# A change to a kernel

A Trainium2 kernel in Tile for eight cores. Each change is traced through the code before it is run; then its result is given, and at the end why.

## The inputs

From the reference program:

~~~python
kernel_name = 'mk_early_fusion_d1_tok_img512_r4_da41ed'
~~~

The reference program's inputs, by name, type and shape, before any split over the cores:

~~~text
x: bfloat16 [128, 3, 176, 208]
txt: bfloat16 [128, 32, 128]
L0_tok_W: bfloat16 [128, 768]
L0_tok_b: bfloat16 [128]
L0_tok_cls_token: bfloat16 [1, 1, 128]
L0_tok_pos_emb: bfloat16 [1, 144, 1]
L0_attn_We1: bfloat16 [128, 256]
L0_attn_be1: bfloat16 [256]
L0_attn_We2: bfloat16 [256, 128]
L0_attn_be2: bfloat16 [128]
L0_attn_Wk1: bfloat16 [128, 256]
L0_attn_bk1: bfloat16 [256]
L0_attn_Wk2: bfloat16 [256, 128]
L0_attn_bk2: bfloat16 [128]
L0_ffn_Wr: bfloat16 [128, 8]
L0_ffn_W1: bfloat16 [8, 128, 512]
L0_ffn_b1: bfloat16 [8, 512]
L0_ffn_W2: bfloat16 [8, 512, 128]
L0_ffn_b2: bfloat16 [8, 128]
~~~

## The kernel

This version passes the check below. Lines that stand in the diff are not repeated here, as marked.

~~~python
from concourse import mybir, bass
from concourse.libnrt import PhysicalAddress, logical_to_physical_core_id
from concourse.kernels.custom_comms.operand import remote_transfer, DstId, get_peer_info
BF = mybir.dt.bfloat16
F32 = mybir.dt.float32
FP = mybir.dt.float16
U32 = mybir.dt.uint32
ALU = mybir.AluOpType
ACTF = mybir.ActivationFunctionType
AX = mybir.AxisListType
GROUPS = [list(range(8))]
NB = 16
NP = 8
T = 176
H = 88
E = 8
J = 24
NT = 15
ROUNDS = 5
NEMB = 5
ORDER = [16, 12, 0, 8, 13, 9, 5, 1, 14, 10, 6, 2, 15, 7, 11, 3, 4]
SKEW = 4
CAP = 1024
def input_shard_spec():
    a = ("core_a", "core_b", "hbm")
    return {"x": (a, None, None, None), "txt": (a, None, None)}
def row_tiles(g):
    k, rho = divmod(g, 2)
    return (4 * k, 4 * k + 3) if rho == 0 else (4 * k + 1, 4 * k + 2)
def kernel(tc, ins, outs):
    nc = tc.nc
    x, txt, out = ins["x"], ins["txt"], outs[0]
    W, bias, cls, pos = (ins["L0_tok_" + n] for n in ("W", "b", "cls_token", "pos_emb"))
    We1, be1, We2, be2, Wk1, bk1, Wk2, bk2 = (
        ins["L0_attn_" + n] for n in ("We1", "be1", "We2", "be2", "Wk1", "bk1", "Wk2", "bk2"))
    Wr, W1, b1, W2, b2 = (ins["L0_ffn_" + n] for n in ("Wr", "W1", "b1", "W2", "b2"))
    PSUM = bass.MemoryType.PSUM
    pid = nc.partition_id()
    mm = nc.tensor.matmul
    import contextlib
    es = contextlib.ExitStack()
    with es:
        cp = es.enter_context(tc.tile_pool(name="const", bufs=1))
        ctile = lambda name, shape, dt: cp.tile(shape, dt, name=name)
        h2 = [ctile(f"h2_{k}", [H, 4, 128], F32) for k in range(NP)]
        xn2 = [ctile(f"xn2_{k}", [H, 4, 128], FP) for k in range(NP)]
        epsc = ctile("epsc", [128, 1], F32)
        nc.vector.memset(epsc[:], 1e-5)
        nc.scalar.preload_act_table_set("natural_log_exp_and_others")
        identF = ctile("identF", [128, 128], F32)
        nc.gpsimd.memset(identF[:], 0.0)
        nc.gpsimd.affine_select(out=identF[:], in_=identF[:], pattern=[[-1, 128]],
                                compare_op=ALU.not_equal, fill=1.0, base=0, channel_multiplier=1)
        identB = ctile("identB", [128, 128], BF)
        nc.vector.tensor_copy(out=identB[:], in_=identF[:])
        identH = ctile("identH", [128, 128], FP)
        nc.vector.tensor_copy(out=identH[:], in_=identF[:])
# ... lines 58 to 63 stand in the diff
        nc.vector.memset(onesF[:], 1.0)
        aux = ctile("aux", [67, NP, 128], BF)
        nc.vector.memset(aux[64:67], 1.0)
        sel = ctile("sel", [67, 2, T], BF)
        nc.gpsimd.memset(sel[:], 0.0)
        nc.gpsimd.memset(sel[64:67, :, 0:144], 1.0)
        nc.gpsimd.affine_select(out=sel[0:64, :, 144:176], in_=sel[0:64, :, 144:176], pattern=[[-32, 2], [-1, 32]],
                                compare_op=ALU.not_equal, fill=1.0, base=0, channel_multiplier=1)
        nc.gpsimd.affine_select(out=sel[64:67, :, 0:144], in_=sel[64:67, :, 0:144], pattern=[[0, 2], [1, 144]],
                                compare_op=ALU.is_ge, fill=0.0, base=-1, channel_multiplier=1000)
        nc.gpsimd.affine_select(out=sel[64:67, :, 0:144], in_=sel[64:67, :, 0:144], pattern=[[0, 2], [-1, 144]],
                                compare_op=ALU.is_ge, fill=0.0, base=1000, channel_multiplier=-1000)
        def wload(name, shape, dt, src, q):
# ... lines 77 to 89 stand in the diff
                for bb in range(2):
                    for c in range(3):
                        src = x[2 * k + bb, c].rearrange("(pw p1) w -> p1 pw w", p1=16)
                        nc.sync.dma_start(out=t[c * 16:c * 16 + 16, bb].rearrange("p (a w) -> p a w", w=208), in_=src)
                tf = t.rearrange("p b w -> p (b w)")
# ... lines 95 to 100 stand in the diff
            nc.gpsimd.dma_start(out=sel[66:67, :, 0:144],
                                in_=pos[0:1, :, 0].unsqueeze(1).broadcast_to([1, 2, 144]))
            We1s = wload("We1s", [128, 256], BF, We1[:, :], nc.scalar)
            Wk1s = wload("Wk1s", [128, 256], BF, Wk1[:, :], nc.scalar)
            We2s = wload("We2s", [128, 2, 128], BF, We2.rearrange("(p c) d -> p c d", c=2), nc.scalar)
            Wk2s = wload("Wk2s", [128, 2, 128], BF, Wk2.rearrange("(p c) d -> p c d", c=2), nc.scalar)
            bvec = ctile("bvec", [128, 6], BF)
            nc.vector.memset(bvec[:], 0.0)
            nc.gpsimd.dma_start(out=bvec[:, 0:2], in_=be1[:].rearrange("(p c) -> p c", c=2))
            nc.gpsimd.dma_start(out=bvec[:, 2:4], in_=bk1[:].rearrange("(p c) -> p c", c=2))
            nc.gpsimd.dma_start(out=bvec[0:64, 4:6], in_=bk2[:].rearrange("(c p) -> p c", c=2))
            bv = ctile("bv", [128, 6], F32)
            nc.vector.tensor_copy(out=bv[:], in_=bvec[:])
            be2s = ctile("be2s", [128, 128], BF)
            nc.vector.memset(be2s[:], 0.0)
            nc.gpsimd.dma_start(out=be2s[0:1], in_=be2[:].unsqueeze(0))
            one0 = ctile("one0", [128, H], BF)
            nc.vector.memset(one0[:], 0.0)
            nc.vector.memset(one0[0:1], 1.0)
            WkP = ctile("WkP", [128, 2, 2, 128], BF)
            nc.vector.memset(WkP[:], 0.0)
            nc.vector.tensor_copy(out=WkP[:, :, :, 0:64], in_=Wk2s.rearrange("p c (q d) -> p c q d", q=2))
            Wrs = wload("Wrs", [128, E], BF, Wr[:, :], nc.gpsimd)
            WrG = ctile("WrG", [128, 16, 128], BF)
            nc.gpsimd.memset(WrG[:], 0.0)
            WrGf = WrG.rearrange("p g m -> p (g m)")
            for e in range(E):
                n = 15 * 129 + 1
                nc.gpsimd.tensor_copy(out=WrGf[:, e * 16:e * 16 + n:129],
                                      in_=Wrs[:, e:e + 1].broadcast_to([128, 16]))
            wps = pmm.tile([96, 8, 128], BF, name="mm")
            Wv = Wsb.rearrange("d (p1 s j c) -> d s j c p1", p1=16, s=2, j=8, c=3)
            Wp = ctile("Wp", [128, 8, 2, 3, 16], BF)
            nc.vector.tensor_copy(out=Wp[:, :, 0], in_=Wv[:, 0])
            nc.scalar.activation(out=Wp[:, :, 1], in_=Wv[:, 1], func=ACTF.Copy)
            for j2 in range(8):
                nc.tensor.transpose(wps[:, j2], Wp[:, j2].rearrange("d s c p -> d (s c p)"), identB[:])
            nc.vector.tensor_copy(out=Wt[:], in_=wps[:])
            embs_bufs = []
            for i in range(NEMB):
# ... lines 141 to 158 stand in the diff
                Xv = Xk.rearrange("p b (n s) -> p b n s", s=16)
                for j2 in range(8):
                    mm(hT[:, :, 1:144], lhsT=Wt[:, j2], rhs=Xv[:, :, :, j2], start=False, stop=(j2 == 7))
                hTs = wp.tile([128, 2, 2, H], F32, name="hTs")
                nc.scalar.activation(out=hTs.rearrange("p b j t -> p b t j"), in_=hT.rearrange("p b (t j) -> p b t j", j=2), func=ACTF.Copy)
                yield
# ... lines 165 to 175 stand in the diff
                    nc.vector.bn_aggr(out=mv[:, i], in_=st[:, i])
                yield
                rs, nm = rstd_of(mv)
                yield
                xn = wp.tile([H, 4, 128], FP, name="xn")
                for i in range(4):
                    nc.gpsimd.tensor_scalar(out=xn[:, i], in0=hb[:, i], scalar1=rs[:, i:i + 1], scalar2=nm[:, i:i + 1],
                                            op0=ALU.mult, op1=ALU.add)
                yield
                xTp = pmm.tile([128, 4, H], FP, name="mm")
                for i in range(4):
                    nc.tensor.transpose(xTp[:, i], xn[:, i], identH[0:H, 0:H])
                xT = wp.tile([128, 4, H], FP, name="xT")
                nc.scalar.activation(out=xT[:], in_=xTp[:], func=ACTF.Copy)
# ... lines 190 to 196 stand in the diff
                        mm(hp[:], lhsT=w[:, c::2], rhs=xT[:], start=True, stop=True)
                        if nm_ == "k" and c == 0:
                            nc.vector.tensor_scalar(out=hs[:, c], in0=hp[:], scalar1=bv[:, col + c:col + c + 1], scalar2=0.0,
                                                    op0=ALU.add, op1=ALU.max)
                        else:
                            nc.scalar.activation(out=hs[:, c], in_=hp[:], func=ACTF.Relu, bias=bv[:, col + c:col + c + 1])
                mlp1("k", Wk1s, 2)
                yield
                mlp1("e", We1s, 0)
                kq = []
                for q in range(2):
# ... lines 208 to 214 stand in the diff
                        nc.scalar.activation(out=ks[:], in_=kp[:], func=ACTF.Identity, bias=bv[:, 4 + q:5 + q])
                    kq.append(ks)
                Ks, Qs = kq
                yield
                ep = pmm.tile([H, 4, 128], F32, name="mm")
                mm(ep[:], lhsT=one0[:], rhs=be2s[:].unsqueeze(1).broadcast_to([128, 4, 128]), start=True, stop=False)
                for i in range(4):
                    for c in range(2):
                        mm(ep[:, i], lhsT=hid["e"][:, c, i], rhs=We2s[:, c], start=False, stop=(i == 3 and c == 1))
                em = embs_bufs[k % NEMB]
                nc.scalar.activation(out=em[:, :, 0:128], in_=ep[:], func=ACTF.Copy)
                scs = []
                for bb in range(2):
                    sc = pmm.tile([H, 2, T], F32, name="mm")
                    scs.append(sc)
                    for jq in range(2):
# ... lines 231 to 237 stand in the diff
                for bb in range(2):
                    mx = mxs[bb]
                    dg = wp.tile([H, 2, H], BF, name=f"dg{bb}")
                    dgs.append(dg)
                    for jq in range(2):
                        nc.gpsimd.tensor_scalar(out=dg[:, jq], in0=identB[0:H, 0:H], scalar1=mx[:, jq:jq + 1], scalar2=-1.0,
                                                op0=ALU.mult, op1=ALU.mult)
                yield
                ATs = []
                for bb in range(2):
                    sT = pmm.tile([H, 2, T], F32, name="mm")
                    for jk in range(2):
                        mm(sT[:, jk], lhsT=Ks[:, 2 * bb + jk], rhs=Qs[:, 2 * bb:2 * bb + 2], start=True, stop=False)
                        mm(sT[:, jk], lhsT=ones[0:H, 0:H], rhs=dgs[bb][:], start=False, stop=True)
                    AT = wp.tile([H, 2, T], FP, name=f"AT{bb}")
                    nc.scalar.activation(out=AT[:], in_=sT[:], func=ACTF.Exp)
                    ATs.append(AT)
                yield
                for bb in range(2):
                    AT = ATs[bb]
                    ot = pmm.tile([H, 2, 129], F32, name="mm")
# ... lines 259 to 272 stand in the diff
                    nc.vector.bn_aggr(out=mv[:, i], in_=st[:, i])
                yield
                rs, nm = rstd_of(mv)
                yield
                for i in range(4):
                    if i < 3:
                        nc.gpsimd.tensor_scalar(out=xn2[k][:, i], in0=h2[k][:, i], scalar1=rs[:, i:i + 1], scalar2=nm[:, i:i + 1],
                                                op0=ALU.mult, op1=ALU.add)
                    else:
                        nc.vector.tensor_scalar(out=xn2[k][:, i], in0=h2[k][:, i], scalar1=mv[:, i, 0:1], scalar2=rs[:, i:i + 1],
                                                op0=ALU.subtract, op1=ALU.mult)
                yield
                x2p = pmm.tile([128, 4, H], FP, name="mm")
                for i in range(4):
                    nc.tensor.transpose(x2p[:, i], xn2[k][:, i], identH[0:H, 0:H])
# ... lines 288 to 310 stand in the diff
            with tc.manual_schedule(engines={EN.PE, EN.Activation, EN.DVE, EN.Pool}):
                while live or started < NP:
# ... lines 313 to 517 stand in the diff
~~~

## The check

Each version is built for the chip and then run in the instruction-level simulator with its race detector on. The run must end, and the outputs must be finite and agree with the reference within bounds. A version can fail by a data race, a semaphore race, a deadlock, NaN or inf, wrong values, a read of memory that it has not written, or a refusal by the build. The simulator fills memory that was never written with NaN and refuses most reads of bytes that still belong to an earlier tile. Tile gives a tile its slot at its first write; tiles of one tag take their slots in the order in which the code first writes them, while other ready work may be reordered; a deadlock over slots is found when the kernel is built.

## Change 1, to the kernel above

~~~diff
--- before.py
+++ after.py
@@ -58,6 +58,27 @@
         Wsb = ctile("Wsb", [128, 768], BF)
         nc.scalar.dma_start(out=Wsb[:], in_=W[:, :])
         Wt = ctile("Wt", [96, 8, 128], BF)
+        pcol = ctile("pcol", [128, 2], F32)
+        nc.gpsimd.iota(pcol[:], pattern=[[H, 2]], base=0, channel_multiplier=1, allow_small_or_imprecise_dtypes=True)
+        m_e = ctile("m_e", [128, E], F32)
+        nc.gpsimd.memset(m_e[:], 1.0)
+        nc.gpsimd.affine_select(out=m_e[:], in_=m_e[:], pattern=[[-16, E]], compare_op=ALU.is_ge, fill=0.0, base=0, channel_multiplier=1)
+        nc.gpsimd.affine_select(out=m_e[:], in_=m_e[:], pattern=[[16, E]], compare_op=ALU.is_ge, fill=0.0, base=15, channel_multiplier=-1)
+        m_g = ctile("m_g", [128, 16], F32)
+        nc.vector.tensor_reduce(out=m_g[:], in_=identF.rearrange("p (e g) -> p g e", e=E), axis=AX.X, op=ALU.add)
+        m_eb = ctile("m_eb", [128, E], BF)
+        nc.vector.tensor_copy(out=m_eb[:], in_=m_e[:])
+        m_gb = ctile("m_gb", [128, 16], BF)
+        nc.vector.tensor_copy(out=m_gb[:], in_=m_g[:])
+        iot = ctile("iot", [96, T], F32)
+        nc.gpsimd.iota(iot[:], pattern=[[1, T]], base=0, channel_multiplier=0, allow_small_or_imprecise_dtypes=True)
+        iob = ctile("iob", [96, T], BF)
+        nc.vector.tensor_copy(out=iob[:], in_=iot[:])
+        fi = ctile("fi", [128, NT], F32)
+        nc.gpsimd.iota(fi[:], pattern=[[1, NT]], base=1, channel_multiplier=0, allow_small_or_imprecise_dtypes=True)
+        frac = ctile("frac", [128, ROUNDS, NT], F32)
+        for r in range(ROUNDS):
+            nc.vector.tensor_scalar(out=frac[:, r], in0=fi[:], scalar1=float(NT + 1) ** -(r + 1), scalar2=None, op0=ALU.mult)
         ones = ctile("ones", [128, 128], BF)
         nc.vector.memset(ones[:], 1.0)
         onesF = ctile("onesF", [128, 128], F32)
@@ -77,13 +98,21 @@
             t = ctile(name, shape, dt)
             q.dma_start(out=t[:], in_=src)
             return t
-        W1s = W2s = b1s = b2b = b2s = None
+        fp_ = es.enter_context(tc.tile_pool(name="ffn", bufs=1))
+        ftile = lambda name, shape, dt: fp_.tile(shape, dt, name=name)
+        W1s = ctile("W1s", [128, E, 512], BF)
+        W2s = ctile("W2s", [128, E, 4, 128], BF)
+        b1b = ctile("b1b", [128, E, 4], BF)
+        b2b = ctile("b2b", [E, 128], BF)
+        b2s = ctile("b2s", [128, E], F32)
+        pmm = es.enter_context(tc.tile_pool(name="pmm", bufs=7, space=PSUM))
+        plg = es.enter_context(tc.tile_pool(name="plg", bufs=1, space=PSUM))
         ab = contextlib.ExitStack()
         with ab:
-            xp = ab.enter_context(tc.tile_pool(name="xp", bufs=4))
-            wp = ab.enter_context(tc.tile_pool(name="wp", bufs=5))
-            pmm = ab.enter_context(tc.tile_pool(name="pmm", bufs=7, space=PSUM))
-            plg = ab.enter_context(tc.tile_pool(name="plg", bufs=1, space=PSUM))
+            wp = ab.enter_context(tc.tile_pool(name="wp", bufs=2))
+            w3 = ab.enter_context(tc.tile_pool(name="w3", bufs=3))
+            w5 = ab.enter_context(tc.tile_pool(name="w5", bufs=4))
+            xp = ab.enter_context(tc.tile_pool(name="xp", bufs=3))
             X = {}
             def load_x(k):
                 t = xp.tile([96, 2, 2288], BF, name="X")
@@ -95,6 +124,7 @@
                 nc.sync.dma_start(out=tf[48:96, 0:4568], in_=tf[0:48, 8:4576])
                 X[k] = t
             load_x(0)
+            load_x(1)
             nc.gpsimd.dma_start(out=aux[0:64], in_=txt.rearrange("(k b) t d -> (b t) k d", b=2))
             nc.gpsimd.dma_start(out=aux[64:65], in_=bias[:].unsqueeze(0).unsqueeze(0).broadcast_to([1, NP, 128]))
             nc.gpsimd.dma_start(out=aux[65:66], in_=cls[0:1].broadcast_to([1, NP, 128]))
@@ -141,18 +171,18 @@
                 t = ctile(f"embs{i}", [H, 4, 129], FP)
                 nc.vector.memset(t[:, :, 128:129], 1.0)
                 embs_bufs.append(t)
-            LG = plg.tile([128, T], F32, name="LG")
+            LG = {}
             def rstd_of(mv):
-                ln = wp.tile([H, 4], F32, name="ln")
+                ln = w5.tile([H, 4], F32, name="ln")
                 nc.scalar.activation(out=ln[:], in_=mv[:, :, 1], func=ACTF.Ln, bias=epsc[0:H])
-                rs = wp.tile([H, 4], F32, name="rs")
+                rs = w5.tile([H, 4], F32, name="rs")
                 nc.scalar.activation(out=rs[:], in_=ln[:], func=ACTF.Exp, scale=-0.5)
-                nm = wp.tile([H, 4], F32, name="nm")
+                nm = w5.tile([H, 4], F32, name="nm")
                 nc.vector.scalar_tensor_tensor(out=nm[:], in0=mv[:, :, 0], scalar=-1.0, in1=rs[:], op0=ALU.mult, op1=ALU.mult)
                 return rs, nm
             def pair(k):
-                if k + 1 < NP:
-                    load_x(k + 1)
+                if k + 2 < NP:
+                    load_x(k + 2)
                 Xk = X.pop(k)
                 hT = pmm.tile([128, 2, T], F32, name="mm")
                 mm(hT[:], lhsT=aux[:, k], rhs=sel[:], start=True, stop=False)
@@ -165,11 +195,11 @@
                 h = pmm.tile([H, 4, 128], F32, name="mm")
                 for i in range(4):
                     nc.tensor.transpose(h[:, i], hTs[:, i // 2, i % 2], identF[:])
-                hb = wp.tile([H, 4, 128], F32, name="hb")
+                hb = w5.tile([H, 4, 128], F32, name="hb")
                 nc.scalar.activation(out=hb[:], in_=h[:], func=ACTF.Copy)
                 yield
-                st = wp.tile([H, 4, 6], F32, name="st")
-                mv = wp.tile([H, 4, 2], F32, name="mv")
+                st = w5.tile([H, 4, 6], F32, name="st")
+                mv = w5.tile([H, 4, 2], F32, name="mv")
                 for i in range(4):
                     nc.vector.bn_stats(out=st[:, i], in_=hb[:, i])
                 for i in range(4):
@@ -190,7 +220,7 @@
                 yield
                 hid = {}
                 def mlp1(nm_, w, col):
-                    hs = wp.tile([128, 2, 4, H], FP, name="hid" + nm_)
+                    hs = w3.tile([128, 2, 4, H], FP, name="hid" + nm_)
                     hid[nm_] = hs
                     for c in range(2):
                         hp = pmm.tile([128, 4, H], F32, name="mm")
@@ -208,7 +238,7 @@
                     kp = pmm.tile([128, 4, H], F32, name="mm")
                     for c in range(2):
                         mm(kp[:], lhsT=WkP[:, c, q], rhs=hid["k"][:, c], start=(c == 0), stop=(c == 1))
-                    ks = wp.tile([128, 4, H], FP, name=f"kq{q}")
+                    ks = w3.tile([128, 4, H], FP, name=f"kq{q}")
                     if q == 0:
                         nc.vector.tensor_scalar(out=ks[:], in0=kp[:], scalar1=bv[:, 4 + q:5 + q], scalar2=None, op0=ALU.add)
                     else:
@@ -231,7 +261,7 @@
                         mm(sc[:, jq], lhsT=Qs[:, 2 * bb + jq], rhs=Ks[:, 2 * bb:2 * bb + 2], start=True, stop=True)
                 dgs, mxs = [], []
                 for bb in range(2):
-                    mx = wp.tile([H, 2], F32, name=f"mx{bb}")
+                    mx = w5.tile([H, 2], F32, name=f"mx{bb}")
                     nc.vector.reduce_max(out=mx[:], in_=scs[bb][:], axis=AX.X)
                     mxs.append(mx)
                 yield
@@ -259,14 +289,14 @@
                     for jq in range(2):
                         for jk in range(2):
                             mm(ot[:, jq], lhsT=AT[:, jk, jq * H:(jq + 1) * H], rhs=em[:, 2 * bb + jk], start=(jk == 0), stop=(jk == 1))
-                    rc = wp.tile([H, 2], F32, name=f"rc{bb}")
+                    rc = w5.tile([H, 2], F32, name=f"rc{bb}")
                     nc.vector.reciprocal(out=rc[:], in_=ot[:, :, 128])
                     for jq in range(2):
                         nc.vector.scalar_tensor_tensor(out=h2[k][:, 2 * bb + jq], in0=ot[:, jq, 0:128], scalar=rc[:, jq:jq + 1],
                                                        in1=hb[:, 2 * bb + jq], op0=ALU.mult, op1=ALU.add)
                 yield
-                st = wp.tile([H, 4, 6], F32, name="st2")
-                mv = wp.tile([H, 4, 2], F32, name="mv2")
+                st = w5.tile([H, 4, 6], F32, name="st2")
+                mv = w5.tile([H, 4, 2], F32, name="mv2")
                 for i in range(4):
                     nc.vector.bn_stats(out=st[:, i], in_=h2[k][:, i])
                 for i in range(4):
@@ -288,23 +318,62 @@
                 x2T = wp.tile([128, 4, H], FP, name="x2T")
                 nc.scalar.activation(out=x2T[:], in_=x2p[:], func=ACTF.Copy)
                 yield
+                if k % 4 == 0:
+                    LG[k // 4] = plg.tile([128, T], F32, name="LG")
                 for rho in range(2):
                     g = 2 * k + rho
                     rhs = x2T[:, 0:4:3] if rho == 0 else x2T[:, 1:3]
-                    mm(LG[:], lhsT=WrG[:, g], rhs=rhs, start=(g == 0), stop=(g == 15))
+                    mm(LG[k // 4][:], lhsT=WrG[:, g], rhs=rhs, start=(g % 8 == 0), stop=(g % 8 == 7))
             def load_ffn():
-                nonlocal W1s, W2s, b1s, b2b, b2s
-                W1s = ctile("W1s", [128, E, 512], BF)
                 nc.sync.dma_start(out=W1s[:], in_=W1.rearrange("e d f -> d e f"))
-                W2s = ctile("W2s", [128, E, 4, 128], BF)
                 nc.sync.dma_start(out=W2s[:], in_=W2.rearrange("e (p c) d -> p e c d", c=4))
-                b1b = ctile("b1b", [128, E, 4], BF)
                 nc.sync.dma_start(out=b1b[:], in_=b1.rearrange("e (p c) -> p e c", c=4))
-                b1s = ctile("b1s", [128, E, 4], F32)
-                nc.vector.tensor_copy(out=b1s[:], in_=b1b[:])
-                b2b = ctile("b2b", [E, 128], BF)
                 nc.sync.dma_start(out=b2b[:], in_=b2[:, :])
-                b2s = ctile("b2s", [128, E], F32)
+            cand = {}
+            def candidates(half):
+                cd = cand[half] = {}
+                cur = cd["L"] = ftile(f"L{half}", [128, T], F32)
+                nc.vector.tensor_copy(out=cur[:], in_=LG[half][:])
+                V = cd["V"] = ftile(f"V{half}", [128, J], F32)
+                I = ftile(f"I{half}", [128, J], U32)
+                for r in range(J // 8):
+                    vs = V[:, 8 * r:8 * r + 8]
+                    nc.vector.max(out=vs, in_=cur[:])
+                    nc.vector.max_index(out=I[:, 8 * r:8 * r + 8], in_max=vs, in_values=cur[:])
+                    if r + 1 < J // 8:
+                        nxt = ftile(f"Lr{half}{r}", [128, T], F32)
+                        nc.vector.match_replace(out=nxt[:], in_to_replace=vs, in_values=cur[:], imm_value=-3.0e38)
+                        cur = nxt
+                        yield
+                idxb = cd["idx"] = ftile(f"idxb{half}", [128, J], BF)
+                nc.vector.tensor_copy(out=idxb[:], in_=I[:])
+                scratch = nc.dram_tensor(f"idx_scratch{half}", [128, J], BF)
+                nc.sync.dma_start(out=scratch[:, :], in_=idxb[:])
+                idxrep = ftile("idxrep", [H, E, 8 * J], BF)
+                nc.sync.dma_start(out=idxrep[:], in_=scratch.rearrange("(e g) j -> e (g j)", e=E)[:, half * 8 * J:(half + 1) * 8 * J]
+                                  .unsqueeze(0).broadcast_to([H, E, 8 * J]))
+                for _ in range(4):
+                    yield
+                P = []
+                for sx in range(2):
+                    p = ftile(f"P{sx}", [H, E, 8, J], BF)
+                    nc.vector.tensor_scalar(out=p.rearrange("p e g j -> p (e g j)"), in0=idxrep.rearrange("p e n -> p (e n)"),
+                                            scalar1=pcol[0:H, sx:sx + 1], scalar2=None, op0=ALU.is_equal)
+                    P.append(p)
+                    yield
+                XE = cd["XE"] = ftile(f"XE{half}", [128, E, 8, J], FP)
+                for g2 in range(4):
+                    gp = pmm.tile([128, 2, E, J], F32, name="mm")
+                    for gg in range(2):
+                        g = half * 8 + 2 * g2 + gg
+                        for sx, i in enumerate(row_tiles(g)):
+                            mm(gp[:, gg], lhsT=xn2[i // 4][:, i % 4], rhs=P[sx][:, :, 2 * g2 + gg], start=(sx == 0), stop=(sx == 1))
+                    o = XE[:, :, 2 * g2:2 * g2 + 2].rearrange("p e g j -> p g e j")
+                    if g2 % 2:
+                        nc.scalar.activation(out=o, in_=gp[:], func=ACTF.Copy)
+                    else:
+                        nc.vector.tensor_copy(out=o, in_=gp[:])
+                    yield
             live = []
             tick, started = 0, 0
             EN = mybir.EngineType
@@ -313,205 +382,180 @@
                     if started < NP and tick % SKEW == 0:
                         live.append([pair(started), 0])
                         started += 1
-                        if started == 5:
+                        if started == 6:
                             load_ffn()
-                    for one in sorted(live, key=lambda o: ORDER.index(o[1])):
+                    if tick == 3 * SKEW + 17:
+                        live.append([candidates(0), 100])
+                    for one in sorted(live, key=lambda o: ORDER.index(o[1]) if o[1] < 100 else o[1]):
                         one[1] += 1
                         if next(one[0], "end") == "end":
                             live.remove(one)
                     tick += 1
-            L = ctile("L", [128, T], F32)
-            nc.vector.tensor_copy(out=L[:], in_=LG[:])
-        fp_ = es.enter_context(tc.tile_pool(name="ffn", bufs=1))
-        ftile = lambda name, shape, dt: fp_.tile(shape, dt, name=name)
-        V = ctile("V", [128, J + 2], F32)
-        I = ctile("I", [128, J], U32)
-        cur = L
-        for r in range(J // 8):
-            vs = V[:, 8 * r:8 * r + 8]
-            nc.vector.max(out=vs, in_=cur[:])
-            nc.vector.max_index(out=I[:, 8 * r:8 * r + 8], in_max=vs, in_values=cur[:])
-            if r + 1 < J // 8:
-                nxt = ctile(f"Lr{r}", [128, T], F32)
-                nc.vector.match_replace(out=nxt[:], in_to_replace=vs, in_values=cur[:], imm_value=-3.0e38)
-                cur = nxt
-        nrm = ctile("nrm", [128, 1], F32)
-        nc.vector.tensor_scalar(out=nrm[:], in0=V[:, 0:1], scalar1=-1.0, scalar2=None, op0=ALU.mult)
-        Wl = ctile("Wl", [128, J], F32)
-        nc.scalar.activation(out=Wl[:], in_=V[:, 0:J], func=ACTF.Exp, bias=nrm[:])
-        dump = ctile("dump", [128, T], F32)
+            for _ in candidates(1):
+                pass
+        sp = es.enter_context(tc.tile_pool(name="sp", bufs=2))
+        L = ftile("L", [128, T], F32)
+        nc.vector.tensor_tensor(out=L[:], in0=cand[0]["L"][:], in1=cand[1]["L"][:], op=ALU.add)
+        nrm = ftile("nrm", [128, 1], F32)
+        nc.vector.tensor_reduce(out=nrm[:], in_=L[:], axis=AX.X, op=ALU.max, negate=True)
+        V = ftile("V", [128, J + 1], F32)
+        dump = ftile("dump", [128, T], F32)
         nc.scalar.activation(out=dump[:], in_=L[:], func=ACTF.Exp, bias=nrm[:], accum_out=V[:, J:J + 1])
-        nc.vector.memset(V[:, J + 1:J + 2], 0.0)
-        idxb = ctile("idxb", [128, J], BF)
-        nc.vector.tensor_copy(out=idxb[:], in_=I[:])
-        idxf = ctile("idxf", [128, J], F32)
-        nc.vector.tensor_copy(out=idxf[:], in_=I[:])
-        scratch = nc.dram_tensor("idx_scratch", [128, J], BF)
-        nc.sync.dma_start(out=scratch[:, :], in_=idxb[:])
-        idxrep = ftile("idxrep", [H, E, 16, J], BF)
-        nc.sync.dma_start(out=idxrep.rearrange("p e g j -> p (e g j)"),
-                          in_=scratch[:, :].rearrange("a b -> (a b)").unsqueeze(0).broadcast_to([H, 128 * J]))
-        RV = ctile("RV", [128, J + 2], F32)
+        nc.vector.tensor_tensor(out=V[:, 0:J], in0=cand[0]["V"][:], in1=cand[1]["V"][:], op=ALU.add)
+        b1s = ftile("b1s", [128, E * 4], F32)
+        nc.vector.scalar_tensor_tensor(out=b1s[:], in0=V[:, J:J + 1].broadcast_to([128, E * 4]), scalar=0.0,
+                                       in1=b1b.rearrange("p e c -> p (e c)"), op0=ALU.mult, op1=ALU.add)
+        RV = ftile("RV", [128, J + 1], F32)
         with tc.collective(replica_groups=GROUPS, shared_outs=[RV[:]], sems=1) as cc:
             inc = cc.remote_dma_broadcast_einops(RV[:], V[:], remote_sem=cc.sems[0],
                                                  rearrange="R (S b) t -> S (R b) t", sizes={"b": 16})
             cc.wait_inc(cc.sems[0], inc, acquire=[RV[:]])
-        pg = es.enter_context(tc.tile_pool(name="pg", bufs=6, space=PSUM))
-        psm = es.enter_context(tc.tile_pool(name="psm", bufs=1, space=PSUM))
-        sp = es.enter_context(tc.tile_pool(name="sp", bufs=2))
-        mmx = ctile("mmx", [128, 2], F32)
+        eul = ftile("eul", [128, J], F32)
+        nc.gpsimd.memset(eul[:], 2.718281828459045)
+        xw = ftile("xw", [128, J], F32)
+        nc.vector.tensor_scalar(out=xw[:], in0=V[:, 0:J], scalar1=nrm[:], scalar2=None, op0=ALU.add)
+        mmx = ftile("mmx", [128, 2], F32)
         nc.vector.tensor_copy(out=mmx[:, 0:1], in_=RV[:, 0:1])
         nc.vector.tensor_scalar(out=mmx[:, 1:2], in0=RV[:, J - 1:J], scalar1=-1.0, scalar2=None, op0=ALU.mult)
-        mdg = ctile("mdg", [128, 2, 128], F32)
+        mdg = ftile("mdg", [128, 2, 128], F32)
         for i in range(2):
             nc.vector.tensor_scalar(out=mdg[:, i], in0=identF[:], scalar1=mmx[:, i:i + 1], scalar2=None, op0=ALU.mult)
-        mrow = psm.tile([128, 2, 128], F32, name="sm")
+        mrow = plg.tile([128, 2, 128], F32, name="LG")
         mm(mrow[:], lhsT=onesF[:], rhs=mdg[:], start=True, stop=True)
-        gm = ctile("gm", [128, 2], F32)
+        gm = ftile("gm", [128, 2], F32)
         nc.vector.reduce_max(out=gm[:], in_=mrow[:], axis=AX.X)
-        ngm = ctile("ngm", [128, 1], F32)
-        nc.vector.tensor_scalar(out=ngm[:], in0=gm[:, 0:1], scalar1=-1.0, scalar2=None, op0=ALU.mult)
-        em_ = ctile("em_", [128, 1], F32)
-        nc.scalar.activation(out=em_[:], in_=RV[:, 0:1], func=ACTF.Exp, bias=ngm[:])
-        se = ctile("se", [128, 1], F32)
-        nc.vector.tensor_tensor(out=se[:], in0=em_[:], in1=RV[:, J:J + 1], op=ALU.mult)
-        zs = psm.tile([128, 1], F32, name="sm")
-        mm(zs[:], lhsT=onesF[:], rhs=se[:], start=True, stop=True)
-        rz = ctile("rz", [128, 1], F32)
-        nc.vector.reciprocal(out=rz[:], in_=zs[:])
-        RET = ctile("RET", [128, 3], F32)
-        nc.vector.tensor_tensor(out=RET[:, 0:1], in0=em_[:], in1=rz[:], op=ALU.mult)
-        lo = ctile("lo", [128, 1], F32)
+        lo = ftile("lo", [128, 1], F32)
         nc.vector.tensor_scalar(out=lo[:], in0=gm[:, 1:2], scalar1=-1.0, scalar2=None, op0=ALU.mult)
-        rng = ctile("rng", [128, 1], F32)
-        nc.vector.tensor_tensor(out=rng[:], in0=gm[:, 0:1], in1=lo[:], op=ALU.subtract)
-        frac = ctile("frac", [128, NT], F32)
-        fi = ctile("fi", [128, NT], F32)
-        nc.gpsimd.iota(fi[:], pattern=[[1, NT]], base=1, channel_multiplier=0, allow_small_or_imprecise_dtypes=True)
-        nc.vector.tensor_scalar(out=frac[:], in0=fi[:], scalar1=1.0 / (NT + 1), scalar2=None, op0=ALU.mult)
-        scale = 1.0
+        rng = ftile("rng", [128, 1], F32)
+        nc.vector.tensor_tensor(out=rng[:], in0=gm[:, 0:1], in1=gm[:, 1:2], op=ALU.add)
+        fst = ftile("fst", [128, ROUNDS, NT], F32)
+        nc.vector.tensor_scalar(out=fst[:], in0=frac[:], scalar1=rng[:], scalar2=None, op0=ALU.mult)
         for r in range(ROUNDS):
-            thr = sp.tile([128, NT], F32, name="thr")
-            step = sp.tile([128, 1], F32, name="step")
-            nc.vector.tensor_scalar(out=step[:], in0=rng[:], scalar1=scale, scalar2=None, op0=ALU.mult)
-            nc.vector.tensor_scalar(out=thr[:], in0=frac[:], scalar1=step[:], scalar2=lo[:], op0=ALU.mult, op1=ALU.add)
-            cmp_ = sp.tile([128, NT, J], F32, name="cmp")
-            nc.vector.tensor_tensor(out=cmp_[:], in0=RV[:, 0:J].unsqueeze(1).broadcast_to([128, NT, J]),
-                                    in1=thr[:].unsqueeze(2).broadcast_to([128, NT, J]), op=ALU.is_ge)
-            cn = sp.tile([128, NT], F32, name="cn")
-            nc.vector.tensor_reduce(out=cn[:], in_=cmp_[:], axis=AX.X, op=ALU.add)
-            cs = psm.tile([128, NT], F32, name="sm")
-            mm(cs[:], lhsT=onesF[:], rhs=cn[:], start=True, stop=True)
+            cmp_ = sp.tile([128, NT, J], BF, name="cmp")
+            nc.vector.scalar_tensor_tensor(out=cmp_[:], in0=RV[:, 0:J].unsqueeze(1).broadcast_to([128, NT, J]), scalar=lo[:],
+                                           in1=fst[:, r].unsqueeze(2).broadcast_to([128, NT, J]), op0=ALU.subtract, op1=ALU.is_ge)
+            cn = sp.tile([128, NT], BF, name="cn")
+            with nc.allow_low_precision(reason="counts up to 24 are exact"):
+                nc.vector.tensor_reduce(out=cn[:], in_=cmp_[:], axis=AX.X, op=ALU.add)
+            cs = plg.tile([128, NT], F32, name="LG")
+            mm(cs[:], lhsT=ones[:], rhs=cn[:], start=True, stop=True)
             ge = sp.tile([128, NT], F32, name="ge")
             cnt = sp.tile([128, 1], F32, name="cnt")
             nc.vector.tensor_scalar(out=ge[:], in0=cs[:], scalar1=float(CAP) - 0.5, scalar2=0.0, op0=ALU.is_ge, op1=ALU.add,
                                     accum_out=cnt[:])
-            scale /= (NT + 1)
             nlo = sp.tile([128, 1], F32, name="nlo")
-            stp = sp.tile([128, 1], F32, name="stp")
-            nc.vector.tensor_scalar(out=stp[:], in0=rng[:], scalar1=scale, scalar2=None, op0=ALU.mult)
-            nc.vector.scalar_tensor_tensor(out=nlo[:], in0=cnt[:], scalar=stp[:], in1=lo[:], op0=ALU.mult, op1=ALU.add)
+            nc.vector.scalar_tensor_tensor(out=nlo[:], in0=cnt[:], scalar=fst[:, r, 0:1], in1=lo[:], op0=ALU.mult, op1=ALU.add)
             lo = nlo
+        xm = ftile("xm", [128, 1], F32)
+        nc.vector.tensor_tensor(out=xm[:], in0=RV[:, 0:1], in1=gm[:, 0:1], op=ALU.subtract)
+        em_ = ftile("em_", [128, 1], F32)
+        nc.gpsimd.tensor_tensor(out=em_[:], in0=eul[:, 0:1], in1=xm[:], op=ALU.pow)
+        se = ftile("se", [128, 1], F32)
+        nc.vector.tensor_tensor(out=se[:], in0=em_[:], in1=RV[:, J:J + 1], op=ALU.mult)
+        zs = plg.tile([128, 1], F32, name="LG")
+        mm(zs[:], lhsT=onesF[:], rhs=se[:], start=True, stop=True)
+        rz = ftile("rz", [128, 1], F32)
+        nc.vector.reciprocal(out=rz[:], in_=zs[:])
+        RET = ftile("RET", [128, 3], F32)
+        nc.vector.tensor_tensor(out=RET[:, 0:1], in0=em_[:], in1=rz[:], op=ALU.mult)
         nc.vector.tensor_copy(out=RET[:, 1:2], in_=lo[:])
         nc.vector.tensor_tensor(out=RET[:, 2:3], in0=RV[:, J - 1:J], in1=lo[:], op=ALU.is_ge)
-        RB = ctile("RB", [128, 3], F32)
+        RB = ftile("RB", [128, 3], F32)
         with tc.collective(replica_groups=GROUPS, shared_outs=[RB[:]], sems=1) as cc:
             inc = cc.remote_dma_broadcast_einops(RB[:], RET[:], remote_sem=cc.sems[0],
                                                  rearrange="R (S b) t -> S (R b) t", sizes={"b": 16})
             cc.wait_inc(cc.sems[0], inc, acquire=[RB[:]])
-        wsl = ctile("wsl", [128, J], F32)
+        Wl = ftile("Wl", [128, J], F32)
+        nc.gpsimd.tensor_tensor(out=Wl[:], in0=eul[:], in1=xw[:], op=ALU.pow)
+        wsl = ftile("wsl", [128, J], F32)
         nc.vector.tensor_scalar(out=wsl[:], in0=V[:, 0:J], scalar1=RB[:, 1:2], scalar2=RB[:, 0:1], op0=ALU.is_ge, op1=ALU.mult)
-        wv = ctile("wv", [128, J], F32)
+        wv = ftile("wv", [128, J], F32)
         nc.vector.tensor_tensor(out=wv[:], in0=wsl[:], in1=Wl[:], op=ALU.mult)
-        pcol = ctile("pcol", [128, 2], F32)
-        nc.gpsimd.iota(pcol[:], pattern=[[H, 2]], base=0, channel_multiplier=1, allow_small_or_imprecise_dtypes=True)
-        P = [ftile(f"P{s}", [H, E, 16, J], BF) for s in range(2)]
-        for s in range(2):
-            nc.vector.tensor_scalar(out=P[s].rearrange("p e g j -> p (e g j)"), in0=idxrep.rearrange("p e g j -> p (e g j)"),
-                                    scalar1=pcol[0:H, s:s + 1], scalar2=None, op0=ALU.is_equal)
-        XE = ftile("XE", [128, E, 16, J], FP)
-        for g2 in range(8):
-            gp = pg.tile([128, 2, E, J], F32, name="pg")
-            for gg in range(2):
-                g = 2 * g2 + gg
-                for s, i in enumerate(row_tiles(g)):
-                    mm(gp[:, gg], lhsT=xn2[i // 4][:, i % 4], rhs=P[s][:, :, g], start=(s == 0), stop=(s == 1))
-            o = XE[:, :, 2 * g2:2 * g2 + 2].rearrange("p e g j -> p g e j")
-            if g2 % 2:
-                nc.scalar.activation(out=o, in_=gp[:], func=ACTF.Copy)
-            else:
-                nc.vector.tensor_copy(out=o, in_=gp[:])
-        bt = psm.tile([128, E], BF, name="sm")
+        bt = plg.tile([128, E], BF, name="LG")
         nc.tensor.transpose(bt[:], b2b[:], identB[0:E, 0:E])
         nc.vector.tensor_copy(out=b2s[:], in_=bt[:])
-        YT = ftile("YT", [128, 16, E, J], BF)
-        for e in range(E):
-            Hs = sp.tile([128, 4, 16 * J], BF, name="Hs")
-            for c in range(4):
-                hp = pg.tile([128, 16 * J], F32, name="pg")
-                mm(hp[:], lhsT=W1s[:, e, c::4], rhs=XE[:, e].rearrange("p g j -> p (g j)"), start=True, stop=True)
-                nc.scalar.activation(out=Hs[:, c], in_=hp[:], func=ACTF.Gelu, bias=b1s[:, e, c:c + 1])
-            yp = pg.tile([128, 16, J], F32, name="pg")
-            for c in range(4):
-                mm(yp.rearrange("p g j -> p (g j)"), lhsT=W2s[:, e, c], rhs=Hs[:, c], start=(c == 0), stop=(c == 3))
-            nc.vector.tensor_scalar(out=YT[:, :, e], in0=yp[:], scalar1=b2s[:, e:e + 1], scalar2=None, op0=ALU.add)
-        m_e = ctile("m_e", [128, E], F32)
-        nc.gpsimd.memset(m_e[:], 1.0)
-        nc.gpsimd.affine_select(out=m_e[:], in_=m_e[:], pattern=[[-16, E]], compare_op=ALU.is_ge, fill=0.0, base=0, channel_multiplier=1)
-        nc.gpsimd.affine_select(out=m_e[:], in_=m_e[:], pattern=[[16, E]], compare_op=ALU.is_ge, fill=0.0, base=15, channel_multiplier=-1)
-        m_g = ctile("m_g", [128, 16], F32)
-        nc.vector.tensor_reduce(out=m_g[:], in_=identF.rearrange("p (e g) -> p g e", e=E), axis=AX.X, op=ALU.add)
-        colp = psm.tile([96, 2, 2, 16], F32, name="sm")
-        for v, src in enumerate((idxf, wv)):
-            am = ctile(f"am{v}", [128, E, J], F32)
-            nc.vector.tensor_tensor(out=am[:], in0=src[:].unsqueeze(1).broadcast_to([128, E, J]),
-                                    in1=m_e[:].unsqueeze(2).broadcast_to([128, E, J]), op=ALU.mult)
+        icol = ftile("icol", [96, 2, 16], BF)
+        icp = plg.tile([96, 2, 16], F32, name="LG")
+        for half in range(2):
+            am = ftile(f"am{half}", [128, E, J], BF)
+            nc.vector.tensor_tensor(out=am[:], in0=cand[half]["idx"][:].unsqueeze(1).broadcast_to([128, E, J]),
+                                    in1=m_eb[:].unsqueeze(2).broadcast_to([128, E, J]), op=ALU.mult)
             for q in range(2):
-                mm(colp[:, v, q], lhsT=am[:, 4 * q:4 * q + 4].rearrange("p e j -> p (e j)"), rhs=m_g[:], start=True, stop=True)
-        col = ctile("col", [96, 2, 2, 16], F32)
-        nc.vector.tensor_copy(out=col[:], in_=colp[:])
-        iot = ctile("iot", [96, T], F32)
-        nc.gpsimd.iota(iot[:], pattern=[[1, T]], base=0, channel_multiplier=0, allow_small_or_imprecise_dtypes=True)
-        iob = ctile("iob", [96, T], BF)
-        nc.vector.tensor_copy(out=iob[:], in_=iot[:])
-        Q = ftile("Q", [96, 2, 16, T], BF)
+                mm(icp[:, q, 8 * half:8 * half + 8], lhsT=am[:, 4 * q:4 * q + 4].rearrange("p e j -> p (e j)"),
+                   rhs=m_gb[:, 8 * half:8 * half + 8], start=True, stop=True)
+        nc.vector.tensor_copy(out=icol[:], in_=icp[:])
+        Q = {}
+        for half in range(2):
+            Q[half] = ftile(f"Q{half}", [96, 2, 8, T], BF)
+            for q in range(2):
+                (nc.gpsimd if q else nc.vector).tensor_tensor(
+                    out=Q[half][:, q], in0=iob[:].unsqueeze(1).broadcast_to([96, 8, T]),
+                    in1=icol[:, q, 8 * half:8 * half + 8].unsqueeze(2).broadcast_to([96, 8, T]), op=ALU.is_equal)
+        wcp = plg.tile([96, 2, 16], F32, name="LG")
+        amw = ftile("amw", [128, E, J], F32)
+        nc.vector.tensor_tensor(out=amw[:], in0=wv[:].unsqueeze(1).broadcast_to([128, E, J]),
+                                in1=m_e[:].unsqueeze(2).broadcast_to([128, E, J]), op=ALU.mult)
         for q in range(2):
-            for g in range(16):
-                nc.vector.tensor_scalar(out=Q[:, q, g], in0=iob[:], scalar1=col[:, 0, q, g:g + 1], scalar2=col[:, 1, q, g:g + 1],
-                                        op0=ALU.is_equal, op1=ALU.mult)
-        Y = ftile("Y", [96, 2, 16, 128], BF)
-        for g2 in range(4):
-            tp = pg.tile([96, 8, 128], BF, name="pg")
-            for gg in range(4):
-                for q in range(2):
-                    nc.tensor.transpose(tp[:, gg * 2 + q], YT[:, 4 * g2 + gg, 4 * q:4 * q + 4].rearrange("p e j -> p (e j)"), identB[:])
-            nc.vector.tensor_copy(out=Y[:, :, 4 * g2:4 * g2 + 4].rearrange("p q g d -> p g q d"),
-                                  in_=tp.rearrange("p (g q) d -> p g q d", q=2))
+            mm(wcp[:, q], lhsT=amw[:, 4 * q:4 * q + 4].rearrange("p e j -> p (e j)"), rhs=m_g[:], start=True, stop=True)
+        wcol = ftile("wcol", [96, 2, 16], F32)
+        nc.vector.tensor_copy(out=wcol[:], in_=wcp[:])
         of = out.rearrange("(r b) (t two) d -> t r b (two d)", two=2, r=8)
-        R = [ftile(f"R{c}", [H, 8, 4, 256], BF) for c in range(4)]
-        for c in range(4):
-            S = ftile(f"S{c}", [H, 4, 256], BF)
-            for kk in range(2):
-                k = 2 * c + kk
-                sc = pg.tile([H, 4, 128], F32, name="pg")
-                for rho in range(2):
-                    g = 2 * k + rho
-                    for s, i in enumerate(row_tiles(g)):
-                        for q in range(2):
-                            mm(sc[:, i % 4], lhsT=Q[:, q, g, s * H:(s + 1) * H], rhs=Y[:, q, g], start=(q == 0), stop=(q == 1))
-                nc.vector.tensor_tensor(out=S[:, 2 * kk:2 * kk + 2].rearrange("p b (j d) -> p (b j) d", j=2), in0=sc[:], in1=h2[k][:], op=ALU.add)
-            with tc.collective(replica_groups=GROUPS, shared_outs=[R[c][:]], sems=1, alternate_barrier_sems=True) as cc:
-                for arm in tc.SwitchCoreId([mybir.EngineType.Pool], n=512):
-                    me = arm.logical % 8
-                    base = arm.logical - me
-                    at = lambda r: PhysicalAddress.from_phys(logical_to_physical_core_id(base + r, arm.node_id_4), node_id=arm.node_id_4)
-                    dst = at(0)
-                    info = get_peer_info(arm.pa, dst)
-                    tot = sum(bin(get_peer_info(at(r), dst).peer_dma_mask).count("1") for r in range(8))
-                    cc.remote_dma_fused([remote_transfer(dst_ids=[DstId(rid=dst.rid, pnc=dst.pnc)], dma_engine_mask=info.peer_dma_mask,
-                                                         remote_sem=cc.sems[0].sem, src=S[:], dst=R[c][:, me])])
-                    if me == 0:
-                        cc.wait_inc(cc.sems[0], tot, acquire=[R[c][:]])
-            with tc.If(pid == 0):
-                for r in range(8):
-                    (nc.sync if r % 2 else nc.scalar).dma_start(out=of[:, r, 4 * c:4 * c + 4, :], in_=R[c][:, r])
+        rp = es.enter_context(tc.tile_pool(name="rp", bufs=1))
+        for half in range(2):
+            XE = cand[half]["XE"]
+            YT = ftile(f"YT{half}", [128, 8, E, J], BF)
+            for e2 in range(E // 2):
+                yp = pmm.tile([128, 2, 8, J], F32, name="mm")
+                for ee in range(2):
+                    e = 2 * e2 + ee
+                    Hs = sp.tile([128, 4, 8 * J], BF, name="Hs")
+                    for c2 in range(2):
+                        hp = pmm.tile([128, 2, 8 * J], F32, name="mm")
+                        for cc_ in range(2):
+                            c = 2 * c2 + cc_
+                            mm(hp[:, cc_], lhsT=W1s[:, e, c::4], rhs=XE[:, e].rearrange("p g j -> p (g j)"), start=True, stop=True)
+                        for cc_ in range(2):
+                            c = 2 * c2 + cc_
+                            nc.scalar.activation(out=Hs[:, c], in_=hp[:, cc_], func=ACTF.Gelu, bias=b1s[:, 4 * e + c:4 * e + c + 1])
+                    for c in range(4):
+                        mm(yp[:, ee].rearrange("p g j -> p (g j)"), lhsT=W2s[:, e, c], rhs=Hs[:, c], start=(c == 0), stop=(c == 3))
+                nc.vector.tensor_tensor(out=YT[:, :, 2 * e2:2 * e2 + 2].rearrange("p g e j -> p e g j"), in0=yp[:],
+                                        in1=b2s[:, 2 * e2:2 * e2 + 2].unsqueeze(2).unsqueeze(3).broadcast_to([128, 2, 8, J]), op=ALU.add)
+            Y = ftile(f"Y{half}", [96, 2, 8, 128], BF)
+            for g4 in range(2):
+                tp = pmm.tile([96, 4, 2, 128], BF, name="mm")
+                for gg in range(4):
+                    for q in range(2):
+                        nc.tensor.transpose(tp[:, gg, q], YT[:, 4 * g4 + gg, 4 * q:4 * q + 4].rearrange("p e j -> p (e j)"), identB[:])
+                g0 = 8 * half + 4 * g4
+                nc.vector.tensor_tensor(out=Y[:, :, 4 * g4:4 * g4 + 4].rearrange("p q g d -> p g q d"), in0=tp[:],
+                                        in1=wcol[:, :, g0:g0 + 4].rearrange("p q g -> p g q").unsqueeze(3).broadcast_to([96, 4, 2, 128]),
+                                        op=ALU.mult)
+            for c in range(2 * half, 2 * half + 2):
+                S = ftile(f"S{c}", [H, 4, 256], BF)
+                R = rp.tile([H, 7, 4, 256], BF, name=f"R{c}")
+                for kk in range(2):
+                    k = 2 * c + kk
+                    sc = pmm.tile([H, 4, 128], F32, name="mm")
+                    for rho in range(2):
+                        g = 2 * k + rho
+                        for sx, i in enumerate(row_tiles(g)):
+                            for q in range(2):
+                                mm(sc[:, i % 4], lhsT=Q[half][:, q, g % 8, sx * H:(sx + 1) * H], rhs=Y[:, q, g % 8], start=(q == 0), stop=(q == 1))
+                    nc.vector.tensor_tensor(out=S[:, 2 * kk:2 * kk + 2].rearrange("p b (j d) -> p (b j) d", j=2), in0=sc[:], in1=h2[k][:], op=ALU.add)
+                with tc.collective(replica_groups=GROUPS, shared_outs=[R[:]], sems=1, alternate_barrier_sems=True) as cc:
+                    for arm in tc.SwitchCoreId([mybir.EngineType.Pool], n=512):
+                        me = arm.logical % 8
+                        base = arm.logical - me
+                        at = lambda r: PhysicalAddress.from_phys(logical_to_physical_core_id(base + r, arm.node_id_4), node_id=arm.node_id_4)
+                        dst = at(0)
+                        masks = [get_peer_info(at(r), dst).peer_dma_mask for r in range(8)]
+                        if me:
+                            cc.remote_dma_fused([remote_transfer(dst_ids=[DstId(rid=dst.rid, pnc=dst.pnc)], dma_engine_mask=masks[me],
+                                                                 remote_sem=cc.sems[0].sem, src=S[:], dst=R[:, me - 1])])
+                        else:
+                            cc.wait_inc(cc.sems[0], sum(bin(m).count("1") for m in masks[1:]), acquire=[R[:]])
+                with tc.If(pid == 0):
+                    nc.sync.dma_start(out=of[:, 0, 4 * c:4 * c + 4, :], in_=S[:])
+                    for r in range(1, 8):
+                        (nc.sync if r % 2 else nc.scalar).dma_start(out=of[:, r, 4 * c:4 * c + 4, :], in_=R[:, r - 1])
~~~

### Trace

1. The hunks, in order.
- Hunk 1: `pcol`, `m_e`, `m_g`, `iot`, `iob`, `fi` move forward; `m_eb`, `m_gb` and `frac` [128,5,15] are new.
- Hunk 2: `ffn`, `pmm` (7 banks), `plg` (1 bank) open for the whole kernel; `wp` 2, `w3` 3, `w5` 4, `xp` 3 slots.
- Hunks 3, 4: `X` is prefetched two ahead; `LG` becomes a dict; `ln`, `rs`, `nm` go to `w5`.
- Hunks 5 to 9: `hb`, `st`, `mv`, `mx`, `rc`, `st2`, `mv2` go to `w5`; `hid*`, `kq*` to `w3`.
- Hunk 10: one `LG` per four pairs; `candidates(half)` with shared tags `idxrep`, `P0`, `P1`.
- Hunk 11: scheduling of `candidates`; merged `L`, `V`; threshold search; GpSimd `pow` and `is_equal`; weights move from `Q` to `Y`; per-half FFN; core 0 stores its own `S`.

2. Do the smaller pools deadlock? `pair` has 17 steps, matching `ORDER`; pair k runs step s at tick 4k+s.
- `hb`: written step 1, last read step 11. Pair 4 needs pair 0's slot at tick 17; it is free after tick 11.
- `xT` (2 slots): steps 5 to 7; pair 2 needs the slot at tick 13.
- `kq*`: steps 7 to 10, 3 slots. `hTs`, `xn`, `dg`, `AT`, `x2T`, `rs`, `nm` live one step.
- `X`: pair 0 loads X2 into the third slot; pair 1 at tick 4 loads X3, and X0 was read at tick 0; pair 5 loads X7 into X4's slot, read at tick 16.
Every wanted slot is released by instructions written earlier.

3. Is `LG[0]` complete when read, and free for `LG[1]`? Pair 3 step 16 is tick 28, with `stop` at g=7. `tick == 3 * SKEW + 17` is 29, where `tensor_copy(out=cur[:], in_=LG[half][:])` runs. `LG[1]` is first written at tick 32, g=8, `start=(g % 8 == 0)` true. Each matmul has the 128-column `WrG[:, g]`, so all 128 partitions are written. The later order on tag `LG` is `mrow`, five `cs`, `zs`, `bt`, `icp`, `wcp`; each reader is written before the next tile, and the largest is 1024 bytes. Banks: 7+1=8.

4. Are the merged values right? `WrGf[:, e*16 + 129g]` is column 16e+g of group g, so half 0 is zero on rows with g≥8 and half 1 on g<8. `L` = L0+L1 is exact, and `nrm` is minus the row maximum, as before. On a zero row `max` gives eight zeros. `V` stays zero through rounds 1 and 2 if `match_replace` replaces one element per value, 16 of 176; the Trainium skill does not say how repeats are treated, so this stays a small doubt. The indices of zero rows go nowhere: the `idxrep` slice takes columns 0:192 (g 0..7) or 192:384 (g 8..15), and `rhs=m_gb[:, 8 * half:8 * half + 8]` is zero on the other half's partitions.

5. `candidates(0)` by tick: 29 to 31 the rounds and both DMAs, 35 and 36 `P0`, `P1`, 37 to 40 the gathers, end at 41, before pair 7 ends at 44. `row_tiles(0)`=(0,3), `row_tiles(7)`=(13,14), so only `xn2[0..3]` are read, the last written at tick 26. The half 1 write of `idxrep` waits for reads at ticks 35 and 36, and of `P*` for reads up to tick 40; the last `load_x` was issued at tick 20, so nothing needed earlier is stuck behind it on the sync queue. `scratch` has one writer and one reader per half; queue order does not order them, so this rests on Tile's dependency tracking of that tensor. `gp` is 1536 bytes, `gg` groups run in sequence, and it is copied out in the same step.

6. SBUF per partition. `const` about 65,800 bytes. `ffn` about 59,600 (`Q` 11,264, `Y` 8,192, `S` 8,192, `P`, `XE`, `YT` 6,144 each, logits 5,632, `idxrep` 3,072, the rest about 4,900). During `ab`: 27,456 + 11,904 + 12,672 + about 10,100 = 62,100. After it: `rp` 4×14,336 = 57,344 plus `sp` about 4,900. Both totals are near 183 KiB; the Trainium skill, "SBUF — State Buffer", gives about 208 KiB usable.

7. Threshold search. `frac[:, r]` = i·16^-(r+1), and `rng` = `gm0 + gm1` = max − min. The old test RV ≥ lo + i/16·16^-r·rng equals the new `subtract`, `is_ge`, apart from rounding. `fst[:, r, 0:1]` is the old `stp`. `cn` ≤ 24 is exact in bf16 and sits under `allow_low_precision`; `cs` sums in fp32 with bf16 `ones`. `nlo` alternates two slots: round 2 takes round 0's slot, last read in round 1.

8. First writes. `b1b`, `b2b`, `W1s`, `W2s` are loaded at `started == 6`, tick 20, and read after the loop. `V[:, J]` comes from `accum_out` and `V[:, 0:J]` from the add, so all 25 columns sent are written. `b1s` = finite·0 + `b1b`, indexed `4 * e + c`, consistent with "(e c)". `eul` is memset before both `pow` calls; exponents `xm`, `xw` are ≤ 0, so results lie in [0,1].

9. Engine legality. The GpSimd operands `eul`, `xm`, `xw`, `iob`, `icol`, `Q` are all in SBUF. Each new VectorE instruction has at most one PSUM input (`yp`, `tp`, `sc`), the limit in the Trainium skill, "PSUM — Partial Sum Buffer". Whether GpSimd `tensor_tensor` accepts `pow` and `is_equal`, and `tensor_reduce` accepts `negate`, the Trainium skill does not say; this stays open as a possible refusal.

10. FFN. `icp` and `wcp` use single matmuls with `start=True` on disjoint columns: bits are cleared, data stays. `yp[:, 1]` starts only after the four matmuls of `yp[:, 0]`, matmuls completing in program order. `yp` plus two `hp` need 3 of 7 slots; `tp` is 2048 bytes. Row (e j) of `Y[:, q, g]` carries `wcol[:, q, g0+gg]`; for half 1, g4=1 that is g 12..15 and local 4..7, matching `g % 8`. One-hot `Q` times weighted `Y` is the old product.

11. Last collective. Cores 1..7 write `R[:, 0..6]`, and core 0 waits for the bit count of `masks[1:]`, the seven senders. Row 0 comes from `S`, rows 1..7 from `R[:, r - 1]`, all under `pid == 0`. Each `R{c}` has its own tag. Its bytes may reuse the `ab` pools, whose last readers precede core 0's `V`, which every sender has waited on through `RV` and `RB`.

12. No printed line gives a certain fault. The open doubts rank as a refusal of the GpSimd ops in step 9, then repeats in `match_replace`. The riskiest new access is the reuse of the single `plg` bank by `LG[1]`, closed by the copy at `tick == 3 * SKEW + 17`, three ticks before its first write. The version is expected to pass.

Verdict before the run: it passes the check (chance of passing: 62 in 100).

### Result

The version was refused by the build.

~~~text
AssertionError: tensor_tensor on nc.gpsimd: is_equal with in0 dt.bfloat16, in1 dt.bfloat16 and out dt.bfloat16 has no Pool-engine datapath: with a floating-point out the Pool engine runs only pow, or add, subtract and mult on floating-point inputs (neuron-cc: NCC_IBIR766 "the Pool engine only supports pow/add/subtract/mult for float TensorTensor", or NCC_IXCG966 / NCC_IXCG083 when in0 is a 32- or 64-bit integer); use nc.vector.tensor_tensor
~~~

## Trying a fix

The message refuses `is_equal` on `nc.gpsimd` with bfloat16 inputs and a bfloat16 output. Step 9 left this open. The one matching call is the new one that fills `Q[half][:, q]` from `iob` and `icol`, all BF: `(nc.gpsimd if q else nc.vector)` picks GpSimd at q=1. With a floating-point output `tensor_tensor` on that engine runs only pow, or add, subtract and mult on floating-point inputs. The repair has to put the q=1 comparison on VectorE, which the message names and which already runs q=0. Changing dtypes would not help while the output stays floating-point. The two other new GpSimd `tensor_tensor` calls, for `em_` and `Wl`, use `pow` on F32, which the message allows, so they stay.

~~~diff
--- before.py
+++ after.py
@@ -489,5 +489,5 @@
             Q[half] = ftile(f"Q{half}", [96, 2, 8, T], BF)
             for q in range(2):
-                (nc.gpsimd if q else nc.vector).tensor_tensor(
+                nc.vector.tensor_tensor(
                     out=Q[half][:, q], in0=iob[:].unsqueeze(1).broadcast_to([96, 8, T]),
                     in1=icol[:, q, 8 * half:8 * half + 8].unsqueeze(2).broadcast_to([96, 8, T]), op=ALU.is_equal)
~~~

Both halves of `Q` now come from VectorE with the same operands, and every value is an exact 0 or 1. No tile, slot or byte is added, and Tile orders the two writes before the `Q` matmuls. The remaining risk is a fault that the refusal hid: repeats in `match_replace`, `negate` in `tensor_reduce`, the `scratch` round trip, or core 0's narrower wait on `R`. None shows as certain in the printed code, so a pass is more likely than not. Chance of passing: 66 in 100.

The patched version was refused by the build.

~~~text
ValueError: After the barrier signal I-2030 (kernel.py:546), the core of switch_core_id arm 4 can reach the next signal on the same semaphore, I-3272 (kernel.py:546), without waiting for the barrier, which an arm waits for. Cores that wait may then go on too early. On that path, issue one of the tc.collective's transfers or signals, or call its wait_entry_barrier.
~~~

### A second try, on top of the first

The GpSimd refusal is gone; a fault that it hid now shows. With `alternate_barrier_sems=True`, the signals I-2030 and I-3272, both at kernel.py:546, use the same semaphore. The message says that arm 4's core can reach the second without waiting for the barrier. The change set this off in the last collective: `if me:` took `cc.remote_dma_fused` from every arm with `me == 0`, whose `cc.wait_inc` only declares a count. Arm 4 is likely such an arm. The repair has to issue a transfer there or wait for the barrier. No printed line shows how `wait_entry_barrier` is called, so the transfer of the passing version returns on core 0, with eight rows in `R` and all eight masks counted. Row 0 is still stored from `S`. The `RV` and `RB` collectives send from every core.

~~~diff
--- before.py
+++ after.py
@@ -534,5 +534,5 @@
             for c in range(2 * half, 2 * half + 2):
                 S = ftile(f"S{c}", [H, 4, 256], BF)
-                R = rp.tile([H, 7, 4, 256], BF, name=f"R{c}")
+                R = rp.tile([H, 8, 4, 256], BF, name=f"R{c}")
                 for kk in range(2):
                     k = 2 * c + kk
@@ -551,11 +551,10 @@
                         dst = at(0)
                         masks = [get_peer_info(at(r), dst).peer_dma_mask for r in range(8)]
-                        if me:
-                            cc.remote_dma_fused([remote_transfer(dst_ids=[DstId(rid=dst.rid, pnc=dst.pnc)], dma_engine_mask=masks[me],
-                                                                 remote_sem=cc.sems[0].sem, src=S[:], dst=R[:, me - 1])])
-                        else:
-                            cc.wait_inc(cc.sems[0], sum(bin(m).count("1") for m in masks[1:]), acquire=[R[:]])
+                        cc.remote_dma_fused([remote_transfer(dst_ids=[DstId(rid=dst.rid, pnc=dst.pnc)], dma_engine_mask=masks[me],
+                                                             remote_sem=cc.sems[0].sem, src=S[:], dst=R[:, me])])
+                        if me == 0:
+                            cc.wait_inc(cc.sems[0], sum(bin(m).count("1") for m in masks), acquire=[R[:]])
                 with tc.If(pid == 0):
                     nc.sync.dma_start(out=of[:, 0, 4 * c:4 * c + 4, :], in_=S[:])
                     for r in range(1, 8):
-                        (nc.sync if r % 2 else nc.scalar).dma_start(out=of[:, r, 4 * c:4 * c + 4, :], in_=R[:, r - 1])
+                        (nc.sync if r % 2 else nc.scalar).dma_start(out=of[:, r, 4 * c:4 * c + 4, :], in_=R[:, r])
~~~

Every arm again issues a transfer, the remedy that the message names, in the form the passing version used. The count covers eight senders, and row r of `R` holds core r's data. Each `R{c}` grows from 14,336 to 16,384 bytes, so `rp` takes 65,536. By step 6's sums the total is near 191 KiB, under about 208 KiB. Hidden faults in `match_replace`, `scratch` or the reused bytes remain possible, but a pass is more likely. Chance of passing: 74 in 100.

The patched version passed the check.

The run confirms the two patches together; the first alone was refused, the second was not run without the first, and the patched version was not run on a chip. That arm 4 has `me == 0` stays an inference, since no printed line maps arm numbers to cores. The last patch cures the barrier fault, since every arm sends again. It gives up part of the change: core 0's copy to itself and the eighth row of `R` return, though nothing reads `R[:, 0]`, as row 0 is still stored from `S`. No other printed collective has an arm that sends nothing.

## Why change 1 failed

The first rule comes from the build's message: with a floating-point output, GpSimd's `tensor_tensor` has only pow, or add, subtract and mult on floating-point inputs, so a comparison has no datapath there. Before the change `Q` was made with `nc.vector.tensor_scalar(... op0=ALU.is_equal ...)`.

The second rule comes from the second message: where some arm waits for a collective's barrier, each core that signals it has to wait for that barrier before it signals again on the same semaphore, and a transfer or signal of the collective, or its `wait_entry_barrier`, supplies the wait. `cc.wait_inc` as called here does not, because it only declares a count. Before the change `cc.remote_dma_fused` stood outside any test of `me`, so core 0 waited as well.

On a chip. The build refuses this version, so no program exists and nothing reaches a chip.

The trace in hindsight. Step 9 reached the `Q` line but checked only that the operands are in SBUF, and it bundled `pow`, `is_equal` and `negate` into one doubt. Step 12 ranked the GpSimd ops first among the doubts and still forecast a pass; its sentence that no printed line gives a certain fault is false, since both refused places are printed. The printed code held the cue: every other `is_equal` or `is_ge` in a tensor op is issued on `nc.vector`, and GpSimd comparisons appear elsewhere only as `compare_op` of `affine_select`, a different instruction. The `pow`, `negate=True` and `match_replace` lines remain in the patched version and did not fail.

Step 11 accepted core 0's arm with `cc.wait_inc` alone. It counted the seven senders rightly and asked when core 0 may read `R`, but not what makes core 0 wait for the entry barrier once it sends nothing. The second message refutes that acceptance. The cue was the new `if me:` around the arm's one transfer, together with `alternate_barrier_sems=True` in a collective that the loops over `half` and `c` open four times in all.

To carry over. When a change puts a `tensor_tensor` on GpSimd, check the ALU op against the dtypes of the output and the inputs as well as the memory of the operands: with a floating-point output only pow, or add, subtract and mult on floating-point inputs, are accepted, so a `tensor_tensor` comparison such as `is_equal` belongs on VectorE. When a change takes the only transfer out of one arm of a collective, while other arms still wait for its barrier, check what makes that core wait for the barrier before its next signal on the same semaphore, since `cc.wait_inc` by default only declares a count.
